# A change to a kernel

A Trainium2 kernel in raw Bass. Each change is traced through the code before it is run; then its result is given, and at the end why.

## The inputs

The reference program's inputs, by name, type and shape:

~~~text
x: float32 [4, 512, 256]
ctx_1024: float32 [4, 1024, 256]
itok_BxS_0_511: int32 [4, 512]
mask_SxS2_fk1: float32 [512, 1024]
L0_attn_Wq: float32 [256, 256]
L0_attn_Wk: float32 [256, 256]
L0_attn_Wv: float32 [256, 256]
L0_attn_Wo: float32 [256, 256]
L0_attn_bo: float32 [256]
L0_xattn_Wq: float32 [256, 256]
L0_xattn_Wkv: float32 [512, 256]
L0_xattn_Wo: float32 [256, 256]
L0_ffn_k0: bool [512, 1024]
L0_ffn_k1: bool [1024, 1024]
L0_ffn_k2: bool [1024, 256]
L0_ffn_s0: float32 []
L0_ffn_s1: float32 []
L0_ffn_s2: float32 []
L1_attn_Wq: float32 [1024, 256]
L1_attn_Wk: float32 [1024, 256]
L1_attn_Wv: float32 [1024, 256]
L1_attn_Wo: float32 [256, 1024]
L1_attn_q_gamma: float32 [64]
L1_attn_q_beta: float32 [64]
L1_attn_k_gamma: float32 [64]
L1_attn_k_beta: float32 [64]
L1_xattn_Wq: float32 [256, 256]
L1_xattn_bq: float32 [256]
L1_xattn_Wk: float32 [256, 256]
L1_xattn_bk: float32 [256]
L1_xattn_Wv: float32 [256, 256]
L1_xattn_bv: float32 [256]
L1_xattn_Wo: float32 [256, 256]
L1_xattn_bo: float32 [256]
L1_ffn_Wr: float32 [256, 8]
L1_ffn_br: float32 [8]
L1_ffn_W1: float32 [8, 256, 512]
L1_ffn_b1: float32 [8, 512]
L1_ffn_W2: float32 [8, 512, 256]
L1_ffn_b2: float32 [8, 256]
~~~

## The kernel

This version passes the check below. Parts that the changes do not touch are left out, as marked.

~~~python
from contextlib import ExitStack
import numpy as np
import concourse.bass as bass
from concourse import mybir
F32 = mybir.dt.float32
F32R = mybir.dt.float32r
I32 = mybir.dt.int32
U8 = mybir.dt.uint8
ALU = mybir.AluOpType
ACT = mybir.ActivationFunctionType
AX = mybir.AxisListType
P = 128
B, S, D = 4, 512, 256
SC = 1024
T, KD, CT = S // P, D // P, SC // P
# ... lines 16 to 18 left out
NOFF = 4
# ... lines 20 to 24 left out
E, ED = 8, 512
EM = ED // P
# ... lines 27 to 30 left out
class Stage:
# ... lines 32 to 37 left out
    def sem_named(self, name):
        if self.outer is not None:
# ... lines 40 to 45 left out
    def __exit__(self, *exc):
        if exc[0] is None:
# ... lines 48 to 60 left out
def decoder(nc, a, out, n_batches=B, last_stage=99):
# ... lines 62 to 64 left out
    L = Buffers()
    L.kv_table = nc.dram_tensor("kv_table", [SC, 2 * D], F32).ap()
    L.PS = top.enter_context(nc.psum_tensor("PS", [P, 8 * 512], F32))
    L.ident = sb("ident", [P, P])
    L.ones = sb("ones", [1, P])
    L.eps = sb("eps", [P, 1])
    L.zero = sb("zero", [P, 1])
    L.sel = {n: sb(f"sel_{n}", [P, 4 * P], F32R) for n in ("q_hi", "q_lo", "k_hi", "k_lo")}
    L.window = sb("window", [P, 2 * P])
    L.causal = sb("causal", [P, P])
    L.a0q = sb("a0q", [P, KD, D])
    L.a0k = sb("a0k", [P, KD, D])
    L.a0v = sb("a0v", [P, KD, D])
    L.a0o = sb("a0o", [P, KD, D])
    L.a0bo = sb("a0bo", [P, D])
    L.x0q = sb("x0q", [P, KD, D])
    L.x0kv = sb("x0kv", [P, KD, 2 * D])
    L.x0o = sb("x0o", [P, KD, D])
    L.k0_words, L.k1_words, L.k2_words = (sb(n, [P, r, c // 4], I32) for n, r, c in (("k0", 2 * KD, F), ("k1", FM, F), ("k2", FM, D)))
    L.k0, L.k1, L.k2 = (w[:, :, :].bitcast(U8) for w in (L.k0_words, L.k1_words, L.k2_words))
    L.scales = sb("scales", [P, 4])
    L.a1q = sb("a1q", [P, KD, LD])
    L.a1k = sb("a1k", [P, KD, LD])
    L.a1v = sb("a1v", [P, KD, LD])
    L.a1o = sb("a1o", [P, LM, D])
    L.gains = sb("gains", [P, 4])
    L.k_gains = sb("k_gains", [P, 2, LH])
    L.x1q = sb("x1q", [P, KD, D])
    L.x1k = sb("x1k", [P, KD, D])
    L.x1v = sb("x1v", [P, KD, D])
    L.x1o = sb("x1o", [P, KD, D])
    L.x1bqk = sb("x1bqk", [P, 2, KD])
    L.x1bv = sb("x1bv", [P, D])
    L.x1bo = sb("x1bo", [P, D])
    L.wr = sb("wr", [P, KD, E])
    L.br = sb("br", [1, E])
    L.b1 = sb("b1", [P, E * EM])
    L.b2 = sb("b2", [E, D])
    L.x_tok = sb("x_tok", [P, T, D])
    L.x_T = sb("x_T", [P, KD, S])
    L.ctx_T = sb("ctx_T", [P, KD, SC])
    L.mixed = sb("mixed", [P, T, D])
    setup(nc, a, L)
    with nc.Fori(0, n_batches) as b:
        with Stage(nc, "layer0") as L.layer:
            load_batch(nc, a, b, L)
            with Stage(nc, "gat", L.layer) as gs:
                context_table(nc, a, b, gs, L)
                window_attention(nc, gs, L)
                if last_stage == 1:
                    project_norm(nc, "a0p", L, L.a0o, L.a0bo)
# ... lines 116 to 119 left out
        with Stage(nc, "layer1") as L.layer:
# ... lines 121 to 124 left out
            if last_stage == 6:
                project_norm(nc, "x1p", L, L.x1o, L.x1bo)
# ... lines 127 to 131 left out
def setup(nc, a, L):
    with Stage(nc, "set") as st:
# ... lines 134 to 144 left out
        b1_rows = st.sb("b1_rows", [E * EM, P])
        jobs = []
        for n, dst in (("L1_attn_Wv", L.a1v), ("L1_attn_Wq", L.a1q), ("L1_attn_Wk", L.a1k),
                       ("L0_xattn_Wq", L.x0q), ("L0_xattn_Wkv", L.x0kv), ("L0_xattn_Wo", L.x0o),
                       ("L1_xattn_Wq", L.x1q), ("L1_xattn_Wk", L.x1k), ("L1_xattn_Wv", L.x1v), ("L1_xattn_Wo", L.x1o)):
# ... lines 150 to 158 left out
        direct = [
# ... lines 160 to 168 left out
            (L.x1bo[:, :], a["L1_xattn_bo"].rearrange("(a n) -> a n", a=1).to_broadcast((P, D))),
# ... lines 170 to 172 left out
            (L.b2[:, :], a["L1_ffn_b2"]),
# ... lines 174 to 184 left out
        with small, nc.Block("setup") as block:
# ... lines 186 to 193 left out
            def _(pool):
                nc.gpsimd.memset(L.ident[:, :], 0.0).then_inc(piece, 1)
# ... lines 196 to 202 left out
                nc.gpsimd.affine_select(out=L.ident[:, :], in_=L.ident[:, :], compare_op=ALU.not_equal, fill=1.0,
# ... lines 204 to 216 left out
            def _(pe):
                pe.wait_ge(piece, 10)
                pe.wait_ge(centred, 4)
                for n, (name, pair, _) in enumerate(jobs):
# ... lines 221 to 223 left out
                    for k, src in enumerate(pair):
# ... lines 225 to 227 left out
                        else:
                            last = nc.tensor.transpose(o, src, L.ident[:, :])
                    last.then_inc(turned, 1)
                pe.wait_ge(loaded, 16 * len(direct))
                nc.tensor.transpose(bank_of(L, 4, E * EM), b1_rows[:, :], L.ident[0:E * EM, 0:E * EM]).then_inc(turned, 1)
            @block.scalar
            def _(act):
# ... lines 235 to 238 left out
                for n, (_, _, to) in enumerate(jobs):
                    if n % 2:
                        act.wait_ge(turned, n + 1)
                        src = bank_of(L, n % 4)[:, 0:2 * P].rearrange("p (k n) -> p k n", k=2)
                        nc.scalar.copy(to, src).then_inc(copied_s, 1)
            @block.vector
            def _(dve):
# ... lines 246 to 255 left out
                for r in range(2):
                    half = slice(r * LH, (r + 1) * LH)
                    other = slice((1 - r) * LH, (2 - r) * LH)
                    nc.vector.tensor_scalar(centre[half, half], L.ident[half, half], -1.0 / LH, None, ALU.add).then_inc(centred, 1)
# ... lines 260 to 270 left out
                step(nc.vector.tensor_copy(L.b1[:, :], bank_of(L, 4, E * EM)))
# ... lines 272 to 274 left out
def bank_of(L, i, n=512):
    return L.PS[:, i * 512:i * 512 + n]
def load_batch(nc, a, b, L):
    with Stage(nc, "load", L.layer) as st:
        ctx = st.sb("ctx", [P, CT, D])
        x_in, ctx_in, turned, cv, cs = (st.sem(n) for n in ("x_in", "ctx_in", "turned", "copied_v", "copied_s"))
        jobs = [([L.x_tok[:, t, k * P:(k + 1) * P] for k in range(KD)], L.x_T[:, :, t * P:(t + 1) * P]) for t in range(T)]
        jobs += [([ctx[:, t, k * P:(k + 1) * P] for k in range(KD)], L.ctx_T[:, :, t * P:(t + 1) * P]) for t in range(CT)]
        with nc.Block("load_batch") as block:
            @block.sync
            def _(sp):
                sp.dma_start(L.x_tok[:, :, :], a["x"][bass.ds(b, 1), :, :].rearrange("a (t p) d -> p (a t) d", p=P)).then_inc(x_in, 16)
            @block.tensor
            def _(pe):
                pe.wait_ge(x_in, 16)
                for n, (pair, _) in enumerate(jobs):
# ... lines 291 to 294 left out
                    for k, src in enumerate(pair):
                        last = nc.tensor.transpose(bank_of(L, n % 4)[:, k * P:(k + 1) * P], src, L.ident[:, :])
                    last.then_inc(turned, 1)
            @block.scalar
            def _(act):
                act.dma_start(ctx[:, :, :], a["ctx_1024"][bass.ds(b, 1), :, :].rearrange("a (t p) d -> p (a t) d", p=P)).then_inc(ctx_in, 16)
                for n, (_, to) in enumerate(jobs):
                    if n % 2:
                        act.wait_ge(turned, n + 1)
                        nc.scalar.copy(to, bank_of(L, n % 4, 2 * P).rearrange("p (k n) -> p k n", k=2)).then_inc(cs, 1)
# ... lines 305 to 310 left out
def store_batch(nc, b, out, L):
    with Stage(nc, "store", L.layer) as st:
        stored = st.sem("stored")
        with nc.Block("store_batch") as block:
            @block.sync
            def _(sp):
                sp.dma_start(out[bass.ds(b, 1), :, :].rearrange("a (t p) d -> p (a t) d", p=P), L.x_tok[:, :, :]).then_inc(stored, 16)
                sp.wait_ge(stored, 16)
def context_table(nc, a, b, gs, L):
# ... lines 320 to 326 left out
    with Stage(nc, "tab", L.layer) as st:
# ... lines 328 to 330 left out
        shifted = st.sb("shifted", [P, T, NOFF])
        tok_in, made, cv, cs, vec = (st.sem(n) for n in ("tok_in", "made", "copied_v", "copied_s", "vec"))
        with nc.Block("table") as block:
# ... lines 334 to 350 left out
            def _(act):
                for n in range(1, CT, 2):
                    act.wait_ge(made, n + 1)
                    nc.scalar.copy(kv[:, n, :], bank_of(L, n % 4)).then_inc(cs, 1)
            @block.vector
            def _(dve):
# ... lines 357 to 362 left out
                for o in range(NOFF):
                    step(nc.vector.tensor_scalar(shifted[:, :, o], tokf[:, :], float(-o), None, ALU.add))
                step(nc.vector.tensor_scalar(gs.keep[:, :, :], shifted[:, :, :], 0.0, None, ALU.is_ge))
                step(nc.vector.tensor_scalar(gs.lowest[:, :, :], shifted[:, :, :], 0.0, LOWEST, ALU.is_lt, ALU.mult))
                nc.vector.tensor_scalar(gs.rows[:, :, :].rearrange("p o t -> p t o"), shifted[:, :, :], 0.0, float(SC - 1),
                                        ALU.max, ALU.min).then_inc(gs.rows_done, 1)
def project_heads(nc, st, L, name, q, k, v, sync=None, pool=None):
# ... lines 370 to 372 left out
    with ExitStack() as tmp:
# ... lines 374 to 379 left out
        with nc.Block(name) as block:
            if sync is not None:
                block.sync(sync)
            if pool is not None:
# ... lines 384 to 411 left out
            def _(act):
# ... lines 413 to 415 left out
                for n in range(NV if v[2] is None else 0):
                    act.wait_ge(v_made, n + 1)
                    nc.scalar.copy(v[3][:, n, :], bank_of(L, 6 + n % 2, D)).then_inc(v_done, 1)
                for n, (w, _, m, c) in enumerate(stack):
                    if n % 2:
                        act.wait_ge(s_made, n + 1)
                        nc.scalar.copy((q, k)[w][3][:, m, cols(c)], bank_of(L, 2 + n % 4)).then_inc(s_s, 1)
            @block.vector
            def _(dve):
                for n, (w, _, m, c) in enumerate(plain):
                    dve.wait_ge(hi_done, n + 1)
                    nc.vector.scalar_tensor_tensor(out=parts[w][1][:, m, cols(c)], in0=bank_of(L, n % 2), scalar=(q, k)[w][2](m),
                                                   in1=parts[w][0][:, m, cols(c)].bitcast(F32), op0=ALU.add, op1=ALU.subtract).then_inc(lo_done, 1)
                for n in range(NV if v[2] is not None else 0):
                    dve.wait_ge(v_made, n + 1)
                    nc.vector.tensor_tensor(v[3][:, n, :], bank_of(L, 6 + n % 2, D), v[2][:, :], ALU.add).then_inc(v_done, 1)
# ... lines 432 to 435 left out
def attend(nc, st, L, name, qS, kS, v, sc, per_unit, keys, mask, slots, sync=None, pool=None, before=None, between=None):
# ... lines 437 to 444 left out
    names = ("cleared", "scored", "masked", "bias", "exped", "turned", "pT_v", "pT_s", "summed", "oT_done", "back", "normed", "vec")
    cleared, scored, masked, bias, exped, turned, pT_v, pT_s, summed, oT_done, back, normed, vec = (st.sem(n) for n in names)
# ... lines 447 to 453 left out
    def copy_turned(copy, eng, n, done):
# ... lines 455 to 457 left out
        if u >= slots:
            eng.wait_ge(summed, (u - slots) // UG + 1)
        copy(pT[:, u % slots, half * nb:(half + 1) * nb, :], bank_of(L, 4 + half, nb * P).rearrange("p (c n) -> p c n", n=P)).then_inc(done, 1)
# ... lines 461 to 466 left out
    with nc.Block(name) as block:
        if sync is not None:
            block.sync(lambda sp: sync(sp, masked))
        if pool is not None:
            block.gpsimd(pool)
        else:
            @block.gpsimd
            def _(pool):
                for u in range(NU):
                    negate(nc.gpsimd, u)
                    if between is not None:
                        between(pool, u)
        @block.tensor
        def _(pe):
# ... lines 481 to 492 left out
            def turn(u, half):
# ... lines 494 to 497 left out
                for n, (i, c) in enumerate(blocks(units[u][0])[half]):
                    at = column(i) + c * P
                    last = nc.tensor.transpose(bank_of(L, 4 + half)[:, n * P:(n + 1) * P], sc[u % 4][:, at:at + P], L.ident[:, :])
                last.then_inc(turned, 1)
            def mix(g, part):
# ... lines 503 to 517 left out
                if part == PARTS - 1:
                    last.then_inc(summed, 1)
            def turn_back(g):
                pe.wait_ge(oT_done, g + 1)
                nc.tensor.transpose(bank_of(L, 6 + g % 2)[:, P:2 * P], oT[:, g % 2, :], L.ident[:, :]).then_inc(back, 1)
# ... lines 523 to 536 left out
        def _(act):
            for n in range(END):
                for g in groups_with_last(n - 3 - PARTS):
                    act.wait_ge(summed, g + 1)
                    nc.scalar.copy(oT[:, g % 2, :], bank_of(L, 6 + g % 2, P)).then_inc(oT_done, 1)
# ... lines 542 to 544 left out
                    for i, h in enumerate(hs):
                        part = sc[n % 4][:, column(i):column(i) + width(t)]
                        nc.scalar.activation(part, part, ACT.Exp, bias=nmx[:, t, h:h + 1], accum_out=den[:, t, h:h + 1]).then_inc(exped, 1)
                if 2 <= n < NU + 2:
                    copy_turned(nc.scalar.copy, act, 2 * (n - 2) + 1, pT_s)
        @block.vector
        def _(dve):
            step = Chain(dve, vec)
            for i in range(2):
                nc.vector.memset(bank_of(L, 6 + i, P), 0.0).then_inc(cleared, 1)
            def normalise(g):
                t, h = g // (H // 4), 4 * (g % (H // 4))
                dve.wait_ge(back, g + 1)
                step(nc.vector.reciprocal(rden[:, t, h:h + 4], den[:, t, h:h + 4]))
                nc.vector.tensor_tensor(
                    L.mixed[:, t, h * HD:(h + 4) * HD].rearrange("p (j d) -> p j d", d=HD),
                    bank_of(L, 6 + g % 2)[:, P:2 * P].rearrange("p (j d) -> p j d", d=PADW)[:, :, 0:HD],
                    rden[:, t, h:h + 4].rearrange("p (j a) -> p j a", a=1).to_broadcast((P, 4, HD)), ALU.mult).then_inc(normed, 1)
            for n in range(END):
                for g in groups_with_last(n - 4 - PARTS):
                    normalise(g)
                if n < NU:
                    t, hs = units[n]
                    if before is not None:
                        before(dve, t, hs)
                    dve.wait_ge(scored, n + 1)
                    if n >= 4:
                        dve.wait_ge(turned, 2 * (n - 3))
                    for i, h in enumerate(hs):
                        at = 2 * (n % 2) * 512 + column(i)
                        nc.vector.tensor_tensor_reduce(out=sc[n % 4][:, column(i):column(i) + width(t)], in0=L.PS[:, at:at + width(t)], in1=mask(t),
                                                       scale=1.0, scalar=LOWEST, op0=ALU.add, op1=ALU.max, accum_out=mx[:, t, h:h + 1]).then_inc(masked, 1)
                    if pool is not None:
                        negate(nc.vector, n)
                if 2 <= n < NU + 2:
                    copy_turned(nc.vector.tensor_copy, dve, 2 * (n - 2), pT_v)
def window_attention(nc, gs, L):
    with Stage(nc, "win", L.layer) as st:
        qS, kS = st.sb("qS", [P, H // 2, S], F32R), st.sb("kS", [P, H // 2, S], F32R)
        v = st.sb("v", [P, T, D])
        def gather(pool):
            pool.wait_ge(gs.rows_done, 1)
            pool.wait_ge(gs.written, 16 * CT)
            for t in range(T):
                for o in range(NOFF):
                    nc.gpsimd.indirect_dma_start(
                        out=gs.selected[:, t, o, :], out_offset=None, in_=L.kv_table,
                        in_offset=bass.IndirectOffsetOnAxis(ap=gs.rows[:, o, t:t + 1], axis=0)).then_inc(gs.gathered[t][o], 16)
        def keys(t):
            return max(t - 1, 0), min(t, 1) + 1
        def no_bias(m):
            return L.zero[:, :]
        project_heads(nc, st, L, "win_project", (L.a0q, L.x_T, no_bias, qS), (L.a0k, L.x_T, no_bias, kS), (L.a0v, L.x_T, None, v))
        sc = st.sb("sc", [P, 4, SC])
        attend(nc, st, L, "window", qS, kS, v, [sc[:, i, :] for i in range(4)], 4, keys, lambda t: L.window[:, 2 * P - P * keys(t)[1]:2 * P], 3, pool=gather)
def project_norm(nc, name, L, weight, bias, sync=None, scalar=None, pool=None):
    with Stage(nc, name, L.layer) as st:
        proj = Projection(nc, st, L, weight, bias)
        with nc.Block(name) as block:
            if sync is not None:
                block.sync(sync)
            @block.gpsimd
            def _(engine):
                proj.on_gpsimd(engine)
                if pool is not None:
                    pool(engine)
# ... lines 611 to 619 stand in the diff
        self.nc, self.L, self.weight, self.bias = nc, L, weight, bias
        self.mT = st.sb("mT", [P, T, KD, P])
        self.res = st.sb("res", [P, T, D])
        self.turned, self.mT_done, self.made, self.biased = (st.sem(n) for n in ("turned", "mT_done", "made", "biased"))
        self.tail = NormTail(nc, st, L, self.res, turned_banks=(6, 7))
    def on_tensor(self, pe, after=None):
        nc, L = self.nc, self.L
        for t in range(T):
            for k in range(KD):
                last = nc.tensor.transpose(bank_of(L, t)[:, k * P:(k + 1) * P], L.mixed[:, t, k * P:(k + 1) * P], L.ident[:, :])
            last.then_inc(self.turned, 1)
        for t in range(T):
            pe.wait_ge(self.mT_done, t + 1)
            o = bank_of(L, 4 + t % 2, D)
            if t >= 2:
                pe.wait_ge(self.tail.added, t - 1)
            for k in range(KD):
                last = nc.tensor.matmul(o, self.mT[:, t, k, :], self.weight[:, k, :], start=(k == 0), stop=(k == KD - 1))
            last.then_inc(self.made, 1)
        self.tail.turn(pe, after)
    def on_scalar(self, act, after=None):
        for t in range(T):
            act.wait_ge(self.turned, t + 1)
            self.nc.scalar.copy(self.mT[:, t, :, :], bank_of(self.L, t, KD * P).rearrange("p (k n) -> p k n", k=KD)).then_inc(self.mT_done, 1)
        self.tail.finish(act, after=after)
    def on_gpsimd(self, pool):
        for t in range(T):
            x = self.L.x_tok[:, t, :]
            self.nc.gpsimd.tensor_tensor(x, x, self.bias[:, :], ALU.add).then_inc(self.biased, 1)
    def on_vector(self, dve):
        step = Chain(dve, self.tail.vec)
        for t in range(T):
            dve.wait_ge(self.made, t + 1)
            dve.wait_ge(self.biased, t + 1)
            self.nc.vector.tensor_tensor(self.res[:, t, :], bank_of(self.L, 4 + t % 2, D), self.L.x_tok[:, t, :], ALU.add).then_inc(self.tail.added, 1)
            dve.wait_ge(self.tail.added, t + 1)
            self.tail.stats_of(step, t)
            if t >= 1:
                self.tail.norm(dve, t - 1)
        self.tail.norm(dve, T - 1)
class NormTail:
    def __init__(self, nc, st, L, res, turned_banks, turn_x=True):
        self.nc, self.L, self.res, self.banks = nc, L, res, turned_banks
        self.stats, self.mv = st.sb("stats", [P, T, 6]), st.sb("mv", [P, T, 2])
        self.std, self.rstd = st.sb("std", [P, T]), st.sb("rstd", [P, T])
        self.added, self.var_done, self.std_done, self.rstd_done, self.new_x, self.x_turned, self.xT_done, self.vec = (
            st.sem(n) for n in ("added", "var_done", "std_done", "rstd_done", "new_x", "x_turned", "xT_done", "vec"))
    def stats_of(self, step, t):
        step(self.nc.vector.bn_stats(self.stats[:, t, :], self.res[:, t, :]))
        self.nc.vector.bn_aggr(self.mv[:, t, :], self.stats[:, t, :]).then_inc(self.var_done, 1)
    def norm(self, dve, t):
        dve.wait_ge(self.std_done, t + 1)
        self.nc.vector.reciprocal(self.rstd[:, t:t + 1], self.std[:, t:t + 1]).then_inc(self.rstd_done, 1)
        dve.wait_ge(self.rstd_done, t + 1)
        self.nc.vector.tensor_scalar(self.L.x_tok[:, t, :], self.res[:, t, :], self.mv[:, t, 0:1], self.rstd[:, t:t + 1],
                                     ALU.subtract, ALU.mult).then_inc(self.new_x, 1)
    def turn_tile(self, pe, t, bank):
        pe.wait_ge(self.new_x, t + 1)
        for k in range(KD):
            last = self.nc.tensor.transpose(bank_of(self.L, bank)[:, k * P:(k + 1) * P],
                                            self.L.x_tok[:, t, k * P:(k + 1) * P], self.L.ident[:, :])
        last.then_inc(self.x_turned, 1)
    def root(self, act, t):
        act.wait_ge(self.var_done, t + 1)
        self.nc.scalar.activation(self.std[:, t:t + 1], self.mv[:, t, 1:2], ACT.Sqrt, bias=self.L.eps[:, :]).then_inc(self.std_done, 1)
    def copy_turned(self, act, t, bank):
        act.wait_ge(self.x_turned, t + 1)
        self.nc.scalar.copy(self.L.x_T[:, :, t * P:(t + 1) * P],
                            bank_of(self.L, bank, KD * P).rearrange("p (k n) -> p k n", k=KD)).then_inc(self.xT_done, 1)
    def turn(self, pe, after=None):
        for t in range(T):
# ... lines 691 to 693 left out
            if after is not None and t >= 1:
                after(t - 1)
        if after is not None:
            after(T - 1)
    def finish(self, act, turned=True, after=None):
        for t in range(T):
            self.root(act, t)
            if turned and t >= 1:
                self.copy_turned(act, t - 1, self.banks[(t - 1) % 2])
                if after is not None and t >= 2:
                    after(t - 2)
        if turned:
            self.copy_turned(act, T - 1, self.banks[(T - 1) % 2])
        if after is not None:
            for t in range(T - 2, T):
                after(t)
def gather_attention(nc, gs, L):
    with Stage(nc, "a0p", L.layer) as before, Stage(nc, "gatt", L.layer) as st:
        proj = Projection(nc, before, L, L.a0o, L.a0bo)
# ... lines 713 to 718 left out
        made, q_done, centred, exped, shares, weighted, mixed_in, mT_done, summed = (
            st.sem(n) for n in ("made", "q_done", "centred", "exped", "shares", "weighted", "mixed_in", "mT_done", "summed"))
# ... lines 721 to 723 left out
        with nc.Block("gather_attention") as block:
            @block.tensor
            def _(pe):
                def query(t):
                    pe.wait_ge(proj.tail.xT_done, t + 1)
# ... lines 729 to 732 left out
                proj.on_tensor(pe, after=query)
                def mix(t):
# ... lines 735 to 737 left out
                    for k in range(KD):
                        for o in range(NOFF):
                            last = nc.tensor.matmul(bank_of(L, 4 + t % 2)[:, k * P:(k + 1) * P], pv[:, t % 2, o, k * P:(k + 1) * P], L.ident[:, :],
                                                    start=(o == 0), stop=(o == NOFF - 1))
                    last.then_inc(mixed_in, 1)
                def output(t):
# ... lines 744 to 748 left out
                    last.then_inc(summed, 1)
# ... lines 750 to 755 left out
            def _(act):
# ... lines 757 to 759 left out
                proj.on_scalar(act, after=take_query)
                for n in range(T + 1):
# ... lines 762 to 764 left out
                    if n >= 1:
                        act.wait_ge(mixed_in, n)
                        nc.scalar.copy(mT[:, n - 1, :, :], bank_of(L, 4 + (n - 1) % 2, KD * P).rearrange("p (k n) -> p k n", k=KD)).then_inc(mT_done, 1)
# ... lines 768 to 773 left out
            def _(pool):
                proj.on_gpsimd(pool)
# ... lines 776 to 787 left out
            def _(dve):
                proj.on_vector(dve)
# ... lines 790 to 792 left out
                def share(t):
                    dve.wait_ge(exped, t + 1)
                    step(nc.vector.tensor_reduce(den[:, t, :], e[:, t, :, :].rearrange("p o h -> p h o"), AX.X, ALU.add))
                    step(nc.vector.reciprocal(rden[:, t, :], den[:, t, :]))
                    nc.vector.tensor_tensor(e[:, t, :, :], e[:, t, :, :], over_rows(rden[:, t, :]), ALU.mult).then_inc(shares, 1)
                for n in range(T + 2):
# ... lines 799 to 806 left out
                    if n < T:
                        step(nc.vector.tensor_reduce(s[:, n, :, :], heads(pk[:, n % 2, :, :]), AX.X, ALU.add))
                        for mask, op in ((gs.keep, ALU.mult), (gs.lowest, ALU.add)):
# ... lines 810 to 813 left out
                    if 2 <= n <= T + 1:
                        t = n - 2
                        dve.wait_ge(summed, t + 1)
                        nc.vector.tensor_tensor(res[:, t, :], bank_of(L, 6 + t % 2, D), L.x_tok[:, t, :], ALU.add).then_inc(tail.added, 1)
# ... lines 818 to 822 left out
def sign_ffn(nc, L):
    NR = 3
    with Stage(nc, "ffn", L.layer) as st:
# ... lines 826 to 835 left out
        names = ("w0_done", "w1_done", "w2_done", "x_hi", "x_lo", "made", "relued", "hi_done", "lo_done", "summed")
        w0_done, w1_done, w2_done, x_hi, x_lo, made, relued, hi_done, lo_done, summed = (st.sem(n) for n in names)
        tail = NormTail(nc, st, L, res, turned_banks=(6, 7))
        NT = 2 * FM
        with nc.Block("sign_ffn") as block:
            @block.gpsimd
            def _(pool):
                for n in range(FM):
                    if n >= NR:
                        pool.wait_ge(made, FM + n - NR + 1)
                    nc.gpsimd.tensor_scalar(w1[:, n % NR, :, :], L.k1[:, :, n * P:(n + 1) * P], 2.0, -1.0, ALU.mult, ALU.add).then_inc(w1_done, 1)
                for k in range(FM):
                    nc.gpsimd.tensor_scalar(w2[:, k, :], L.k2[:, k, :], 2.0, -1.0, ALU.mult, ALU.add).then_inc(w2_done, 1)
            @block.tensor
            def _(pe):
# ... lines 851 to 870 left out
                for t in range(T):
# ... lines 872 to 877 left out
                    last.then_inc(summed, 1)
                tail.turn(pe)
            @block.scalar
            def _(act):
                nc.scalar.copy(x2[0][:, :, :], L.x_T[:, :, :]).then_inc(x_hi, 1)
                for n in range(NT):
# ... lines 884 to 890 left out
                    nc.scalar.copy((h1 if n < FM else h2)[0][:, n % FM, :], full[:, n % 4, :]).then_inc(hi_done, 1)
                tail.finish(act)
            @block.vector
            def _(dve):
# ... lines 895 to 909 left out
                for t in range(T):
                    dve.wait_ge(summed, t + 1)
                    nc.vector.scalar_tensor_tensor(out=res[:, t, :], in0=bank_of(L, 4 + t % 2, D), scalar=L.scales[:, 2:3],
                                                   in1=L.x_tok[:, t, :], op0=ALU.mult, op1=ALU.add).then_inc(tail.added, 1)
# ... lines 914 to 918 left out
def linear_attention(nc, L):
    HM = LM // 2
    HW = LD // 2
    with Stage(nc, "lin", L.layer) as st:
# ... lines 923 to 932 left out
        names = ("made", "squared", "sum_done", "rooted", "normed", "v_done", "kg_half", "kg_done", "turned", "T_s", "T_v",
                 "scored", "masked", "mixed_in", "oT_done", "cleared", "stated", "state_done", "summed")
        (made, squared, sum_done, rooted, normed, v_done, kg_half, kg_done, turned, T_s, T_v,
         scored, masked, mixed_in, oT_done, cleared, stated, state_done, summed) = (st.sem(n) for n in names)
# ... lines 937 to 939 left out
        with nc.Block("linear") as block:
            @block.tensor
            def _(pe):
# ... lines 943 to 953 left out
                def turn(t, what):
                    for half in range(2):
# ... lines 956 to 964 left out
                        for i in range(HM):
                            m = half * HM + i
                            last = nc.tensor.transpose(bank_of(L, 2 + half)[:, i * P:(i + 1) * P], tok[:, t % 2, what, m * P:(m + 1) * P], L.ident[:, :])
# ... lines 968 to 1007 left out
                def output(t):
# ... lines 1009 to 1012 left out
                    last.then_inc(summed, 1)
# ... lines 1014 to 1036 left out
            def _(act):
# ... lines 1038 to 1052 left out
                def take_v(t):
                    for half in range(2):
# ... lines 1055 to 1057 left out
                        nc.scalar.copy(v[:, t % 2, half * HW:(half + 1) * HW], bank_of(L, half)).then_inc(v_done, 1)
# ... lines 1059 to 1061 left out
                for t in range(T):
# ... lines 1063 to 1074 left out
                    for half in range(2):
                        act.wait_ge(mixed_in, 2 * t + half + 1)
                        nc.scalar.copy(oT[:, half * HM:(half + 1) * HM, :], bank_of(L, 6 + half).rearrange("p (m n) -> p m n", n=P)).then_inc(oT_done, 1)
# ... lines 1078 to 1084 left out
            def _(pool):
                nc.gpsimd.memset(state[:, :, :], 0.0).then_inc(cleared, 1)
                for t in range(T - 1):
                    for half in range(2):
# ... lines 1089 to 1096 left out
                        nc.gpsimd.tensor_tensor(heads(kg[:, t % 2, cols]), heads(kg[:, t % 2, cols]), beta, ALU.add).then_inc(kg_done, 1)
            @block.vector
            def _(dve):
                step = Chain(dve, tail.vec)
                def squares(t, what, half):
                    n = 4 * t + 2 * what + half
                    dve.wait_ge(squared, n + 1)
                    nc.vector.tensor_reduce(ssum[:, n, :], heads(sq[:, n % 2, :]), AX.X, ALU.add).then_inc(sum_done, 1)
# ... lines 1105 to 1118 left out
                for t in range(T):
                    for what in range(2):
                        dve.wait_ge(turned, 4 * t + 2 * what + 2)
                        nc.vector.tensor_scalar(qkT[:, what, HM:LM, :], bank_of(L, 3).rearrange("p (m n) -> p m n", n=P),
                                                L.gains[:, 2 * what:2 * what + 1], L.gains[:, 2 * what + 1:2 * what + 2], ALU.mult, ALU.add).then_inc(T_v, 1)
# ... lines 1124 to 1137 left out
                    if t + 1 < T:
                        for half in range(2):
                            dve.wait_ge(stated, 2 * t + half + 1)
                            for j in range(2):
                                rows = slice(j * LH, (j + 1) * LH)
                                new = bank_of(L, 2 + half)[rows, :].rearrange("p (m n) -> p m n", n=P)[:, :, rows]
                                old = state[rows, half * HM:(half + 1) * HM, rows]
                                if t == 0:
                                    dve.wait_ge(cleared, 1)
                                    nc.vector.tensor_copy(old, new).then_inc(state_done, 1)
                                else:
                                    nc.vector.tensor_tensor(old, old, new, ALU.add).then_inc(state_done, 1)
                    dve.wait_ge(summed, t + 1)
                    nc.vector.tensor_tensor(res[:, t, :], bank_of(L, 4, D), L.x_tok[:, t, :], ALU.add).then_inc(tail.added, 1)
                    dve.wait_ge(tail.added, t + 1)
                    tail.stats_of(step, t)
                tail.norm(dve, T - 1)
def cross_attention(nc, a, L):
    with Stage(nc, "cross", L.layer) as st:
        qS, kS = st.sb("qS", [P, H // 2, S], F32R), st.sb("kS", [P, H // 2, SC], F32R)
        v = st.sb("v", [P, CT, D])
        def bias_of(i):
            return lambda m: L.x1bqk[:, i, m:m + 1]
        mask = st.sb("mask", [P, 2, SC])
        mask_in, mask_done = [st.sem("mask_in0"), st.sem("mask_in1")], st.sem("mask_done")
        CHUNKS = 4
        def load(sp, t):
            sp.dma_start(mask[:, t % 2, :], a["mask_SxS2_fk1"][t * P:(t + 1) * P, :]).then_inc(mask_in[t % 2], 16)
        def load_first(sp):
            for t in range(2):
                load(sp, t)
        def load_rest(sp, masked):
            for t in range(2, T):
                sp.wait_ge(masked, H * (t - 1))
                load(sp, t)
        def scale(pool, t, c):
            pool.wait_ge(mask_in[t % 2], 16 * (t // 2 + 1))
            part = mask[:, t % 2, c * SC // CHUNKS:(c + 1) * SC // CHUNKS]
            nc.gpsimd.tensor_scalar(part, part, NEG, None, ALU.mult).then_inc(mask_done, 1)
        def scale_rest(pool, u):
            t, c = u // H + 1, u % H - H // 2
            if 2 <= t < T and 0 <= c < CHUNKS:
                scale(pool, t, c)
        def mask_ready(dve, t, hs):
            if hs[0] == 0:
                dve.wait_ge(mask_done, CHUNKS * (t + 1))
        project_heads(nc, st, L, "cross_project", (L.x1q, L.x_T, bias_of(0), qS), (L.x1k, L.ctx_T, bias_of(1), kS),
                      (L.x1v, L.ctx_T, L.x1bv, v), sync=load_first, pool=lambda pool: [scale(pool, t, c) for t in range(2) for c in range(CHUNKS)])
        rest = st.sb("sc", [P, 2, SC])
        sc = [L.ctx_T[:, 0, :], L.ctx_T[:, 1, :], rest[:, 0, :], rest[:, 1, :]]
        attend(nc, st, L, "cross", qS, kS, v, sc, 1, lambda t: (0, CT), lambda t: mask[:, t % 2, :], 7,
               sync=load_rest, before=mask_ready, between=scale_rest)
def experts(nc, a, b, out, L):
    PROD = ((0, 0), (1, 0), (0, 1))
    with Stage(nc, "moe", L.layer) as st:
        def pair(name, shape):
            return [st.sb(f"{name}_{w}", shape, F32R) for w in ("hi", "lo")]
        w1, w2 = st.sb("w1", [P, 2, KD, ED]), st.sb("w2", [P, 2, EM, D])
        w1p, w2p = pair("w1", [P, 2, KD, ED]), pair("w2", [P, 2, EM, D])
        w_in = [st.sem("w_in0"), st.sem("w_in1")]
        w1_hi, w2_hi, w1_lo, w2_lo = (st.sem(n) for n in ("w1_hi", "w2_hi", "w1_lo", "w2_lo"))
        def load(sp, e):
            sp.dma_start(w1[:, e % 2, :, :], a["L1_ffn_W1"][e].rearrange("(k p) n -> p k n", p=P)).then_inc(w_in[e % 2], 16)
            sp.dma_start(w2[:, e % 2, :, :], a["L1_ffn_W2"][e].rearrange("(k p) n -> p k n", p=P)).then_inc(w_in[e % 2], 16)
        def high_w1(act, e):
            act.wait_ge(w_in[e % 2], 32 * (e // 2 + 1))
            nc.scalar.copy(w1p[0][:, e % 2, :, :], w1[:, e % 2, :, :]).then_inc(w1_hi, 1)
# ... lines 1205 to 1214 stand in the diff
        logit, prob, rest, top8, cw = (st.sb(n, [P, T, E]) for n in ("logit", "prob", "rest", "top8", "cw"))
        lmax, lden = st.sb("lmax", [P, T]), st.sb("lden", [P, T])
        cwT = st.sb("cwT", [E, T, P])
        acc = L.mixed
        names = ("x_hi", "x_lo", "routed", "shifted", "exped", "cw_done", "cw_turned", "cwT_done", "biased", "acc_done",
                 "made", "relued", "hi_done", "lo_done", "summed")
        (x_hi, x_lo, routed, shifted, exped, cw_done, cw_turned, cwT_done, biased, acc_done,
# ... lines 1222 to 1227 stand in the diff
                for e in range(2, E):
                    sp.wait_ge(w1_lo, e - 1)
                    sp.wait_ge(w2_lo, e - 1)
                    load(sp, e)
                for t in range(T):
                    sp.wait_ge(tail.new_x, t + 1)
                    sp.dma_start(out[bass.ds(b, 1), t * P:(t + 1) * P, :].rearrange("a p d -> p (a d)"), L.x_tok[:, t, :]).then_inc(stored, 16)
                sp.wait_ge(stored, 16 * T)
            @block.gpsimd
            def _(pool):
                for e in range(E):
                    if e + 1 < E:
                        low_w1(pool, e + 1)
                    pool.wait_ge(w2_hi, e + 1)
                    nc.gpsimd.tensor_tensor(w2p[1][:, e % 2, :, :], w2[:, e % 2, :, :], w2p[0][:, e % 2, :, :].bitcast(F32), ALU.subtract).then_inc(w2_lo, 1)
            @block.tensor
            def _(pe):
                def up(e):
                    pe.wait_ge(w1_lo, e + 1)
                    for m in range(EM):
                        n = e * EM + m
                        if n >= 4:
                            pe.wait_ge(relued, n - 3)
                        for k in range(KD):
                            for i, (p, q) in enumerate(PROD):
                                if n == 0 and i == 2:
                                    pe.wait_ge(x_lo, 1)
                                last = nc.tensor.matmul(bank_of(L, n % 4), w1p[p][:, e % 2, k, m * P:(m + 1) * P], x2[q][:, k, :],
                                                        start=(k == 0 and i == 0), stop=(k == KD - 1 and i == 2))
                        last.then_inc(made, 1)
# ... lines 1258 to 1266 stand in the diff
                            for i, (p, q) in enumerate(PROD):
                                last = nc.tensor.matmul(bank_of(L, 4 + n % 4, D), hp[p][:, e % 2, k, t * P:(t + 1) * P], w2p[q][:, e % 2, k, :],
                                                        start=(k == 0 and i == 0), stop=(k == EM - 1 and i == 2))
                        last.then_inc(summed, 1)
                pe.wait_ge(x_hi, 1)
                up(0)
                for t in range(T):
                    o = bank_of(L, 4)[:, t * E:(t + 1) * E]
                    nc.tensor.matmul(o, L.ones[:, :], L.br[:, :], start=True, stop=False)
                    for k in range(KD):
# ... lines 1277 to 1291 stand in the diff
            @block.scalar
            def _(act):
                def relu(n):
                    act.wait_ge(made, n + 1)
                    if n >= 4:
                        act.wait_ge(lo_done, n - 3)
                    nc.scalar.activation(full[:, n % 4, :], bank_of(L, n % 4), ACT.Relu, bias=L.b1[:, n:n + 1]).then_inc(relued, 1)
                    act.wait_ge(relued, n + 1)
                    e, m = n // EM, n % EM
                    if e >= 2:
                        act.wait_ge(summed, T * (e - 1))
                    nc.scalar.copy(hp[0][:, e % 2, m, :], full[:, n % 4, :]).then_inc(hi_done, 1)
# ... lines 1304 to 1318 stand in the diff
                tail.finish(act, turned=False)
            @block.vector
            def _(dve):
                step = Chain(dve, tail.vec)
                dve.wait_ge(x_hi, 1)
                nc.vector.tensor_tensor(x2[1][:, :, :], L.x_T[:, :, :], x2[0][:, :, :].bitcast(F32), ALU.subtract).then_inc(x_lo, 1)
                def low(n):
# ... lines 1326 to 1336 stand in the diff
                    if e >= 2:
                        dve.wait_ge(summed, T * (e - 1))
                    nc.vector.tensor_copy(w2p[0][:, e % 2, :, :], w2[:, e % 2, :, :]).then_inc(w2_hi, 1)
                high_w2(0)
                for n in range(EM):
                    low(n)
                dve.wait_ge(routed, T)
                step(nc.vector.tensor_copy(logit[:, :, :], bank_of(L, 4, T * E).rearrange("p (t e) -> p t e", e=E)))
                step(nc.vector.tensor_reduce(lmax[:, :], logit[:, :, :], AX.X, ALU.max))
                for t in range(T):
                    nc.vector.tensor_scalar(logit[:, t, :], logit[:, t, :], lmax[:, t:t + 1], None, ALU.subtract).then_inc(shifted, 1)
                dve.wait_ge(exped, T)
                step(nc.vector.reciprocal(lden[:, :], lden[:, :]))
                for t in range(T):
                    step(nc.vector.tensor_scalar(prob[:, t, :], prob[:, t, :], lden[:, t:t + 1], None, ALU.mult))
                    step(nc.vector.max(top8[:, t, :], prob[:, t, :]))
                    step(nc.vector.memset(top8[:, t, 2:E], -1.0))
                    step(nc.vector.match_replace(rest[:, t, :], top8[:, t, :], prob[:, t, :], 0.0))
                    nc.vector.tensor_tensor(cw[:, t, :], prob[:, t, :], rest[:, t, :], ALU.subtract).then_inc(cw_done, 1)
                high_w2(1)
# ... lines 1357 to 1374 stand in the diff
                    if t >= 1:
                        tail.norm(dve, t - 1)
                tail.norm(dve, T - 1)
_INS = ["x", "ctx_1024", "itok_BxS_0_511", "mask_SxS2_fk1",
        "L0_attn_Wq", "L0_attn_Wk", "L0_attn_Wv", "L0_attn_Wo", "L0_attn_bo",
        "L0_xattn_Wq", "L0_xattn_Wkv", "L0_xattn_Wo",
        "L0_ffn_k0", "L0_ffn_k1", "L0_ffn_k2", "L0_ffn_s0", "L0_ffn_s1", "L0_ffn_s2",
        "L1_attn_Wq", "L1_attn_Wk", "L1_attn_Wv", "L1_attn_Wo",
        "L1_attn_q_gamma", "L1_attn_q_beta", "L1_attn_k_gamma", "L1_attn_k_beta",
        "L1_xattn_Wq", "L1_xattn_bq", "L1_xattn_Wk", "L1_xattn_bk", "L1_xattn_Wv", "L1_xattn_bv",
        "L1_xattn_Wo", "L1_xattn_bo",
        "L1_ffn_Wr", "L1_ffn_br", "L1_ffn_W1", "L1_ffn_b1", "L1_ffn_W2", "L1_ffn_b2"]
def kernel(**inputs):
    import numpy as _np
    import concourse.bacc as _bacc
    from concourse import mybir as _mybir
    from concourse.bass_utils import run_bass_kernel_spmd as _run
    nc = _bacc.Bacc("TRN2", target_bir_lowering=False, num_devices=1)
    arrays, aps = {}, {}
    for name in _INS:
        v = _np.ascontiguousarray(inputs[name])
        v = v.view(_np.int32) if v.dtype == _np.bool_ else v
        v = v.reshape(1) if v.ndim == 0 else v
        arrays[f"in_{name}"] = v
        aps[name] = nc.dram_tensor(f"in_{name}", v.shape, _mybir.dt.from_np(v.dtype), kind="ExternalInput").ap()
    out = nc.dram_tensor("out_x", (B, S, D), _mybir.dt.float32, kind="ExternalOutput").ap()
    decoder(nc, aps, out)
    return _run(nc, [arrays], core_ids=[0]).results[0]["out_x"]
~~~

## The check

Each version is built for the chip and then run in the instruction-level simulator with its race detector on. The run must end, and the outputs must be finite and agree with the reference within bounds. A version can fail by a data race, a semaphore race, a deadlock, NaN or inf, wrong values, a read of memory that it has not written, or a refusal by the build. The simulator fills memory that was never written with NaN and refuses most reads of bytes that still belong to an earlier tile. The race detector takes semaphore waits and drains, with what follows from them, as order. Queue order serves between TensorE's matmuls and transposes, except in the row-tile case below; on another engine it does not order a compute instruction's write after an earlier compute instruction's read, whatever the distance. It also counts as data races, when nothing orders them, two engines on one PSUM bank and 32-partition quadrant, reads included; two matmuls from different row tiles of one tiling mode into one bank and quadrant; and two Pool instructions in which different Q7 cores both read or both write the same 16 partitions, the cores being counted from each operand's start partition. A wait on an engine's compute instruction covers its earlier compute instructions. Most reads of SBUF or PSUM bytes last written under another tensor's name are refused, padding included.

## Change 1, to the kernel above

~~~diff
--- before.py
+++ after.py
@@ -611,9 +611,7 @@
             block.tensor(proj.on_tensor)
             @block.scalar
             def _(engine):
-                proj.on_scalar(engine)
-                if scalar is not None:
-                    scalar(engine)
+                proj.on_scalar(engine, after=scalar)
             block.vector(proj.on_vector)
 class Projection:
     def __init__(self, nc, st, L, weight, bias):
@@ -1205,10 +1203,13 @@
         def low_w1(pool, e):
             pool.wait_ge(w1_hi, e + 1)
             nc.gpsimd.tensor_tensor(w1p[1][:, e % 2, :, :], w1[:, e % 2, :, :], w1p[0][:, e % 2, :, :].bitcast(F32), ALU.subtract).then_inc(w1_lo, 1)
+        def high_first(t):
+            if t == 0:
+                high_w1(nc.scalar, 0)
         def load_first(sp):
             for e in range(2):
                 load(sp, e)
-        project_norm(nc, "x1p", L, L.x1o, L.x1bo, sync=load_first, scalar=lambda act: high_w1(act, 0), pool=lambda pool: low_w1(pool, 0))
+        project_norm(nc, "x1p", L, L.x1o, L.x1bo, sync=load_first, scalar=high_first, pool=lambda pool: low_w1(pool, 0))
         x2 = pair("x", [P, KD, S])
         full = st.sb("full", [P, 4, S])
         hp = pair("h", [P, 2, EM, S])
@@ -1222,6 +1223,8 @@
          made, relued, hi_done, lo_done, summed) = (st.sem(n) for n in names)
         tail = NormTail(nc, st, L, acc, turned_banks=None)
         stored = st.sem("stored")
+        def place(e, t):
+            return (e + (e > 0)) * T + t
         with nc.Block("experts") as block:
             @block.sync
             def _(sp):
@@ -1258,9 +1261,9 @@
                 def down(e):
                     pe.wait_ge(w2_lo, e + 1)
                     for t in range(T):
-                        n = e * T + t
+                        n = place(e, t)
                         if n >= 4:
-                            pe.wait_ge(acc_done, T + n - 3)
+                            pe.wait_ge(acc_done, n - 3)
                         for k in range(EM):
                             if t == 0:
                                 pe.wait_ge(lo_done, e * EM + k + 1)
@@ -1277,15 +1280,18 @@
                         last = nc.tensor.matmul(o, L.x_T[:, k, t * P:(t + 1) * P], L.wr[:, k, :], start=False, stop=(k == KD - 1))
                     last.then_inc(routed, 1)
                 up(1)
+                down(0)
+                pe.wait_ge(acc_done, 1)
                 for t in range(T):
                     pe.wait_ge(cw_done, t + 1)
-                    nc.tensor.transpose(bank_of(L, 5)[0:E, t * P:(t + 1) * P], cw[:, t, :], L.ident[:, :]).then_inc(cw_turned, 1)
-                for t in range(T):
-                    pe.wait_ge(cwT_done, 1)
-                    nc.tensor.matmul(bank_of(L, 6 + t % 2)[:, (t // 2) * D:(t // 2 + 1) * D], cwT[:, t, :], L.b2[:, :], start=True, stop=True).then_inc(biased, 1)
-                pe.wait_ge(acc_done, T)
-                down(0)
-                for e in range(2, E):
+                    nc.tensor.transpose(bank_of(L, 4)[0:E, t * P:(t + 1) * P], cw[:, t, :], L.ident[:, :]).then_inc(cw_turned, 1)
+                up(2)
+                pe.wait_ge(cwT_done, 1)
+                for t in range(T):
+                    pe.wait_ge(acc_done, t + 1)
+                    nc.tensor.matmul(bank_of(L, 4 + t, D), cwT[:, t, :], L.b2[:, :], start=True, stop=True).then_inc(biased, 1)
+                down(1)
+                for e in range(3, E):
                     up(e)
                     down(e - 1)
                 down(E - 1)
@@ -1304,15 +1310,15 @@
                 nc.scalar.copy(x2[0][:, :, :], L.x_T[:, :, :]).then_inc(x_hi, 1)
                 high_w1(act, 1)
                 for e in range(E):
+                    if e == 2:
+                        act.wait_ge(cw_turned, T)
+                        nc.scalar.copy(cwT[:, :, :], bank_of(L, 4)[0:E, :].rearrange("e (t p) -> e t p", p=P)).then_inc(cwT_done, 1)
                     for m in range(EM):
                         relu(e * EM + m)
                     if e == 0:
                         for t in range(T):
                             act.wait_ge(shifted, t + 1)
                             nc.scalar.activation(prob[:, t, :], logit[:, t, :], ACT.Exp, accum_out=lden[:, t:t + 1]).then_inc(exped, 1)
-                    if e == 1:
-                        act.wait_ge(cw_turned, T)
-                        nc.scalar.copy(cwT[:, :, :], bank_of(L, 5)[0:E, :].rearrange("e (t p) -> e t p", p=P)).then_inc(cwT_done, 1)
                     if 1 <= e < E - 1:
                         act.wait_ge(made, EM * e)
                         high_w1(act, e + 1)
@@ -1326,11 +1332,13 @@
                     dve.wait_ge(hi_done, n + 1)
                     e, m = n // EM, n % EM
                     nc.vector.tensor_tensor(hp[1][:, e % 2, m, :], full[:, n % 4, :], hp[0][:, e % 2, m, :].bitcast(F32), ALU.subtract).then_inc(lo_done, 1)
-                def add(n):
-                    e, t = n // T, n % T
-                    dve.wait_ge(summed, n + 1)
-                    dve.wait_ge(acc_done, n + 1)
-                    nc.vector.scalar_tensor_tensor(out=acc[:, t, :], in0=bank_of(L, 4 + n % 4, D), scalar=cw[:, t, e:e + 1], in1=acc[:, t, :],
+                def add(e, t):
+                    n = place(e, t)
+                    dve.wait_ge(summed, e * T + t + 1)
+                    if n >= 1:
+                        dve.wait_ge(acc_done, n)
+                    nc.vector.scalar_tensor_tensor(out=acc[:, t, :], in0=bank_of(L, 4 + n % 4, D), scalar=cw[:, t, e:e + 1],
+                                                   in1=L.x_tok[:, t, :] if e == 0 else acc[:, t, :],
                                                    op0=ALU.mult, op1=ALU.add).then_inc(acc_done, 1)
                 def high_w2(e):
                     dve.wait_ge(w_in[e % 2], 32 * (e // 2 + 1))
@@ -1357,18 +1365,20 @@
                 for n in range(EM, 2 * EM):
                     low(n)
                 for t in range(T):
-                    dve.wait_ge(biased, t + 1)
-                for t in range(T):
-                    nc.vector.tensor_tensor(acc[:, t, :], bank_of(L, 6 + t % 2)[:, (t // 2) * D:(t // 2 + 1) * D], L.x_tok[:, t, :], ALU.add).then_inc(acc_done, 1)
-                for e in range(2, E + 1):
-                    if e < E:
-                        high_w2(e)
-                    for m in range(EM if e < E else 0):
+                    add(0, t)
+                for e in range(2, E):
+                    high_w2(e)
+                    for m in range(EM):
                         low(e * EM + m)
+                    if e == 2:
+                        for t in range(T):
+                            dve.wait_ge(biased, t + 1)
+                            dve.wait_ge(acc_done, T + t)
+                            nc.vector.tensor_tensor(acc[:, t, :], bank_of(L, 4 + t, D), acc[:, t, :], ALU.add).then_inc(acc_done, 1)
                     for t in range(T):
-                        add((e - 2) * T + t)
-                for t in range(T):
-                    add((E - 1) * T + t)
+                        add(e - 1, t)
+                for t in range(T):
+                    add(E - 1, t)
                 for t in range(T):
                     dve.wait_ge(acc_done, E * T + t + 1)
                     tail.stats_of(step, t)
~~~

### Trace

1. Hunks in order.
   - H1: `project_norm` passes `scalar` as `after=` of `on_scalar`.
   - H2: new `high_first(t)` calls `high_w1(nc.scalar, 0)` once. It touches w_in[0], w1p[0] and w1_hi.
   - H3: `place(e, t)` gives slot numbers for banks 4-7 and acc_done.
   - H4: `down` waits on acc_done by `place`.
   - H5: PE order becomes up(1), down(0), transposes into bank 4, up(2), bias matmuls into banks 4..7, down(1), and so on. `pe.wait_ge(acc_done, T)` is removed, and `pe.wait_ge(cw_done, t + 1)` no longer precedes down(0).
   - H6: ACT takes cwT from bank 4 before relu(8).
   - H7: `add(e, t)` reads x_tok when e is 0.
   - H8: DVE order becomes add(0, t), then the bias add inside e == 2, then add(e-1, t).

2. H1/H2. `finish` calls `after(t - 2)` when t is 2 or more, so `high_first(0)` runs at t = 2, after root(2) and copy_turned(1). The later calls, with t = 1, 2 and 3, do nothing. `high_w1` waits w_in[0] >= 32, which comes from two DMAs issued by `load_first` in the same block. Pool's `low_w1(pool, 0)` waits w1_hi >= 1, which this call supplies. Other callers pass `scalar=None`, so `after` is None. The ACT queue is delayed only by a DMA that depends on nothing in ACT. No cycle here.

3. H3/H4 numbers. place(0, t) = 0..3, bias adds take 4..7, place(1, t) = 8..11, and place(7, t) = 32..35. Since `(e + (e > 0)) * T` is a multiple of 4, n % 4 = t, and the banks are 4 + t. acc_done totals 36. The last waits are `E * T + t + 1` = 33..36, matching add(7, t). down(1), n = 8, waits acc_done >= 5, the bias add of tile 0 that read bank 4. down(7), n = 32, waits 29, which is add(6, 0). The counts agree.

4. Could the new order deadlock? up(2) n = 8..11 waits relued 5..8, from relu(4..7), which precede ACT's wait for cw_turned. cw_turned needs acc_done >= 1, which is add(0, 0). That add follows low(4..7), which need relu(4..7), and these need only up(1) and the Exps. The Exps need `shifted` from DVE, which needs routed = 4, issued before up(1). relu(8) then needs made 9, and its hp copy needs summed >= 4 from down(0). high_w1(2) needs w_in[0] = 64. That is load(2) after w1_lo >= 1 and w2_lo >= 1, both early. The bias adds need cwT_done, then biased; down(1) follows them. No cycle.

5. Transposes and bias. Bank 4 is last read by add(0, 0), and `pe.wait_ge(acc_done, 1)` precedes the transposes. The bias matmul into bank 4 follows cwT_done >= 1, which covers the ACT read. Banks 5..7 follow acc_done >= t + 1. All of these are ordered.

6. Bank 4 before down(0). The router writes `o = bank_of(L, 4)[:, t * E:(t + 1) * E]`, and DVE reads it with `step(nc.vector.tensor_copy(logit[:, :, :], bank_of(L, 4, T * E)...))` after `dve.wait_ge(routed, T)`. down(0), t = 0, n = 0 writes bank 4 columns 0..255 with start=True. Which wait puts that write after the copy? `if n >= 4` is false, so there is no acc_done wait. The remaining PE waits must be taken one at a time.
   - `pe.wait_ge(w2_lo, 1)`: Pool's e = 0 step, after high_w2(0) and low_w1(1). Neither follows the logit copy.
   - `pe.wait_ge(lo_done, e * EM + k + 1)`: values 1..4, from low(0..3). DVE issues these before `dve.wait_ge(routed, T)`, so they precede the copy.
   - up(1): w1_lo >= 2, which depends on high_w1(act, 1), before ACT's loop. Also relued >= 1..4, from relu(0..3), which precede the Exps that wait on `shifted`.

7. No transitive path is found either. The first ACT events after the copy are the Exps, followed by relu(4). A wait on relued >= 5 would carry that to PE, but up(1) ends at relued >= 4. The old program had the transposes' `pe.wait_ge(cw_done, t + 1)` before down(0), and cw follows the logit copy. That is the wait which moved behind down(0). up(1) takes 24 matmuls of time, but time is not a wait. The Trainium skill's PSUM page says a TensorE write and a VectorE read in one bank and quadrant must be semaphore-guarded by bank, and here the columns overlap outright (0..31). This is a data race.

8. cw read by add(0, t). `cw[:, t, :]` is written by DVE with `.then_inc(cw_done, 1)`, with no DVE wait on it. Formerly `dve.wait_ge(biased, t + 1)` implied it, through the PE transposes. Now add(0, 0) waits only `summed` >= 1, and down(0) does not wait cw_done. The intervening low(4..7) waits hi_done, which reaches back through relu(4..7) and the Exps to `shifted`, earlier than cw. The Trainium skill's Vector page treats a same-engine read after write as needing a semaphore, though it notes that an intervening op removed the staleness measured on the chip. As order by waits, this edge is missing too, as a second and weaker race.

9. Remaining places. In add(0, t), in1 is x_tok, an SBUF operand written in the earlier block, and in0 is PSUM. That is one PSUM tensor input, which is legal. The bias add has one PSUM input and follows acc_done >= T + t, so acc from add(0, t) has landed. cwT is written by ACT before the bias matmuls, with cwT_done waited. Slot sums do not change, since no buffer is added.

10. Ranking. The missing order between the logit copy from bank 4 and down(0)'s first matmul holds on every schedule, since no wait connects them; the cw read lacks one as well. Both are the same kind of failure. Values would probably come out right in simulated time, and no deadlock was found. The forecast is a data race report on PSUM bank 4, or on cw.

Verdict before the run: it fails with a data race (chance of passing: 4 in 100).

### Result

The version failed with a data race.

~~~text
PsumBankConflict: PSUM bank conflict (core 0): PE WRITE(PS) and the earlier DVE READ(PS) both use PSUM bank 4, partitions 0-31, and nothing orders them: the earlier instruction is DVE instruction #781 and engine PE is only synchronized with DVE instructions through #777.
Prior Instruction I-7424 : DVE TensorCopy wait:S[moe_routed]>=4 out=[dt.float32@moe_logit_set:[[32, 128], [1, 32]]] in=[dt.float32@PS_set+2048:[[4096, 128], [1, 32]]]  update:S[moe_vec]++1
Current Instruction I-6546 :  PE Matmult wait:S[moe_lo_done]>=1 out=[dt.float32@PS_set+2048:[[4096, 128], [1, 256]]] in=[dt.float32r@moe_w2_hi_set:[[2048, 128], [1, 256]], dt.float32r@moe_h_hi_set:[[4096, 128], [1, 128]]] start_tensor_calc=True stop_tensor_calc=False tile_size=(128, 128) tile_position=(0, 0) 
~~~

## Trying a fix

Steps 6 and 7 found this fault: DVE #781 is the `logit` copy from bank 4, and PE, synchronized only through #777, starts `down(0)`. A PE wait on `shifted` orders the copy without awaiting the softmax. Step 8's `cw` read needs its own DVE wait on `cw_done`.

~~~diff
--- before.py
+++ after.py
@@ -1281,4 +1281,5 @@
                     last.then_inc(routed, 1)
                 up(1)
+                pe.wait_ge(shifted, 1)
                 down(0)
                 pe.wait_ge(acc_done, 1)
@@ -1366,4 +1367,5 @@
                     low(n)
                 for t in range(T):
+                    dve.wait_ge(cw_done, t + 1)
                     add(0, t)
                 for e in range(2, E):
~~~

`shifted` >= 1 follows the bank 4 copy on DVE, so `down(0)` writes after that read. DVE reaches it from `routed`, issued before `up(1)`, so no cycle arises. The `cw_done` waits count 1 to 4, all issued earlier on DVE. No count or buffer changes. Recounting `acc_done` to 36 and the bank hand-overs shows no second fault; the remaining risk lies in left-out lines. Chance of passing: 88 in 100.

The patched version passed the check.

The run confirms the wait on `shifted`, though the patched version was not run on a chip. It cures the race; `down(0)` gives up its overlap with the logit copy, the maximum and the first subtraction. "needs its own DVE wait" is false for tiles 1 to 3, which the `acc_done` waits cover, and tile 0 is likely covered by the next tile's `step(...)` calls (`Chain` is left out). No run tested the `cw_done` hunk alone.

## Why change 1 failed

By the check's rule, two engines on one PSUM bank and quadrant need order from waits or drains, with what follows from them. Before the change, `pe.wait_ge(acc_done, T)`, beside the `cw_done` waits, also kept `down(0)` behind the copy. A chip is exposed too: the Trainium skill's PSUM page has a TensorE write against a VectorE read there raise PSUM_COLLISION and corrupt reads, if they coincide; a late copy would read overwritten logits.

The trace in hindsight. Step 6 decided it, by taking the waits of `up(1)` and `down(0)` before the n = 0 write one at a time. The x_lo wait of `up(0)`, which it leaves out, is earlier still.

Step 8 is false for tiles 1 to 3 where it says "this edge is missing too", and step 10 repeats it with "the cw read lacks one as well". For t >= 1, `dve.wait_ge(acc_done, n)` waits on the previous add, which DVE issues after all four cw writes, so it covers them. For add(0, 0), the `step(...)` calls of t = 1 follow the write of cw tile 0; their waits on vec likely cover it, though `Chain` is left out. The patched version adds `cw_done` waits there, so its pass does not settle that point.

Step 4 is false in one detail: relu(4..7) do not need only up(1) and the Exps, since `act.wait_ge(lo_done, n - 3)` also asks for lo_done 1..4. Those come from low(0..3), which DVE issues before the logit copy, so no cycle follows.

To carry over. When a matmul group is moved earlier, list the last access, read or write, of each other engine to its PSUM bank and quadrants, and every wait left before its first write. A slot formula that waits only from n >= 4 says nothing about other users of the bank before slot 0.
